# A change to a kernel

A Trainium2 kernel in raw Bass. Each change is traced through the code before it is run; then its result is given, and at the end why.

## The inputs

From the reference program:

~~~python
kernel_name = 'mk_adj_resnorm_d2_adj_r2_4f6245'
~~~

The reference program's inputs, by name, type and shape:

~~~text
x: float32 [16, 512, 256]
adj: int32 [16, 512, 512]
L0_gnn_W1: float32 [256, 512]
L0_gnn_att_src1: float32 [4, 128]
L0_gnn_att_dst1: float32 [4, 128]
L0_gnn_b1: float32 [512]
L0_gnn_W2: float32 [512, 256]
L0_gnn_att_src2: float32 [1, 256]
L0_gnn_att_dst2: float32 [1, 256]
L0_gnn_b2: float32 [256]
L1_gnn_W: float32 [256, 256]
L1_gnn_a: float32 [512, 1]
~~~

## The kernel

This version passes the check below. Parts that the changes do not touch are left out, as marked.

~~~python
from contextlib import ExitStack
import concourse.bass as bass
from concourse import mybir
P = 128
F32 = mybir.dt.float32
BF16 = mybir.dt.bfloat16
I32 = mybir.dt.int32
ALU = mybir.AluOpType
ACT = mybir.ActivationFunctionType
MASKED = -9.0e15
SLOPE = 0.2
EPS = 1e-5
LOWEST = -3.0e38
class Unit:
    def __init__(self, kind, index, per_batch, batch, parity, half):
        self.kind = kind
        self.index = index
        self.batch = batch
        self.parity = parity
        self.half = half
        self.per_batch = per_batch
        self.flow = "x" if kind == "h" else kind
    def count(self, per_unit, done):
        return self.batch * (self.per_batch * per_unit) + (self.index * per_unit + done)
def gat_kernel(nc, x, adj, W1, as1, ad1, b1, W2, as2, ad2, b2, W3, a3, out):
    B, N, D = x.shape
    HF = W1.shape[1]
    H, F = as1.shape
    NB = N // P
    KD = D // P
    KH = HF // P
    DO = W2.shape[1]
    DX = DO + 2
    FOLDS = 2 * KD * H + 2 * KH + 2 * KD + 2
    assert F == P and N == 512 and KH == H and DO == D and W3.shape[1] == DO
    with ExitStack() as ctx:
# ... lines 37 to 42 left out
        ident = sb("ident", [P, P])
# ... lines 44 to 46 left out
        w1 = sb("w1", [P, KD, HF])
        w2 = sb("w2", [P, KH, DX])
        w3 = sb("w3", [P, KD, DX])
        src1 = sb("src1", [P, KD, 97])
        dst1 = sb("dst1", [P, KD, H])
# ... lines 52 to 55 left out
        x_in = sb("x_in", [P, 2, NB, D])
# ... lines 57 to 59 left out
        val1 = sb("val1", [P, 2, NB, HF])
        col1 = sb("col1", [P, 2, NB, H])
        adj_in = sb("adj_in", [P, NB, N], I32)
        mask_n = sb("mask_n", [P, NB, N], BF16)
        x_t = sb("x_t", [P, KD, N])
        rows1 = sb("rows1", [97, N])
        row1 = sb("row1", [P, H, N])
        low1 = sb("low1", [P, H, N])
        h_t = sb("h_t", [P, KH, N])
        val2 = sb("val2", [P, NB, DX])
        val3 = sb("val3", [P, NB, DX])
        cols2 = sb("cols2", [P, NB])
        cols3 = sb("cols3", [P, NB])
        rows2 = sb("rows2", [1, N])
        rows3 = sb("rows3", [1, N])
        row2 = sb("row2", [P, N])
        row3 = sb("row3", [P, N])
        low2 = sb("low2", [P, N])
        low3 = sb("low3", [P, N])
        xb2 = sb("xb2", [P, NB, D])
        res1 = sb("res1", [P, NB, D])
        x1 = sb("x1", [P, NB, D])
        x1_t = sb("x1_t", [P, KD, N])
        act3 = sb("act3", [P, NB, D])
# ... lines 84 to 89 left out
        score = sb("score", [P, 2, NB, N])
        prob = sb("prob", [P, NB, N])
        top = sb("top", [P, 2, NB])
        zsum = sb("zsum", [P, 2, NB])
        zinv = sb("zinv", [P, 2, NB])
# ... lines 95 to 97 left out
        bT = [bank("bT0"), bank("bT1")]
        bU = [bank("bU0"), bank("bU1")]
        bG = [bank("bG0"), bank("bG1")]
        bR = bank("bR")
        bS = bank("bS")
# ... lines 103 to 112 left out
        x_loaded = [sem("x_loaded0"), sem("x_loaded1")]
        out_stored = sem("out_stored")
        mask_made = sem("mask_made")
        masks_turned = sem("masks_turned")
        masks_out = sem("masks_out")
        diag_saved = sem("diag_saved")
        mask_ready = sem("mask_ready")
        xt_turned = sem("xt_turned")
        xt_ready = sem("xt_ready")
        rows1_done = sem("rows1_done")
        cols1_done = sem("cols1_done")
        rows1_ready = sem("rows1_ready")
        row1_ready = sem("row1_ready")
        low1_ready = sem("low1_ready")
        col1_ready = sem("col1_ready")
        val1_done = sem("val1_done")
        val1_ready = sem("val1_ready")
        val2_done = sem("val2_done")
        val2_ready = sem("val2_ready")
        rows2_done = sem("rows2_done")
        rows2_ready = sem("rows2_ready")
        row2_ready = sem("row2_ready")
        low2_ready = sem("low2_ready")
        cols2_ready = sem("cols2_ready")
        val3_done = sem("val3_done")
        val3_ready = sem("val3_ready")
        rows3_done = sem("rows3_done")
        rows3_ready = sem("rows3_ready")
        row3_ready = sem("row3_ready")
        low3_ready = sem("low3_ready")
        cols3_ready = sem("cols3_ready")
        x1t_turned = sem("x1t_turned")
        x1t_ready = sem("x1t_ready")
        mask_copied = sem("mask_copied")
        diag_back = sem("diag_back")
        flows = ("x", "L2", "L3")
        leaky_ready = {f: sem(f"leaky_ready_{f}") for f in flows}
        y_ready = {f: sem(f"y_ready_{f}") for f in flows}
        e_ready = {f: sem(f"e_ready_{f}") for f in flows}
        zinv_ready = {f: sem(f"zinv_ready_{f}") for f in flows}
        scaled = {f: sem(f"scaled_{f}") for f in ("x", "L3")}
        turned = {f: sem(f"turned_{f}") for f in ("x", "L2")}
        prob_ready = {f: sem(f"prob_ready_{f}") for f in ("x", "L2")}
        att_done = {f: sem(f"att_done_{f}") for f in flows}
# ... lines 157 to 159 left out
        h_ready = sem("h_ready")
        xb2_ready = sem("xb2_ready")
        res1_ready = sem("res1_ready")
        stats1 = sem("stats1")
        moments1 = sem("moments1")
        var1 = sem("var1")
        rstd1 = sem("rstd1")
        x1_ready = sem("x1_ready")
        act3_ready = sem("act3_ready")
        leaky3_ready = sem("leaky3_ready")
        res2_ready = sem("res2_ready")
        stats2 = sem("stats2")
        moments2 = sem("moments2")
        var2 = sem("var2")
        rstd2 = sem("rstd2")
        y_out_ready = sem("y_out_ready")
# ... lines 176 to 189 stand in the diff
                body(n, n % 2, n)
            with engine.Fori(1, 1 + pairs) as pair:
                body(pair * 2 + 1, 1, None)
                body(pair * 2 + 2, 0, None)
            for n in range(3 + 2 * pairs, B + 2):
                body(n, n % 2, n)
        class At:
            def __init__(self, n_at):
                inside = n_at is None
                self.heads = inside or n_at < B
                self.tail = inside or 1 <= n_at <= B
# ... lines 201 to 208 stand in the diff
        def _(sp):
            def load(n, p, at_start):
                if not at_start:
                    sp.wait_ge(mask_made, n * NB)
                sp.dma_start(adj_in[:], adj[n].rearrange("(b p) s -> p b s", p=P)).then_inc(adj_loaded, 16)
            def load_x(n, p, waits):
                if waits:
                    sp.wait_ge(xb2_ready, n - 1)
                sp.dma_start(x_in[:, p], x[n].rearrange("(b p) f -> p b f", p=P)).then_inc(x_loaded[p], 16)
# ... lines 218 to 222 left out
            sp.dma_start(w2[:, :, 0:DO], W2.rearrange("(k p) n -> p k n", p=P)).then_inc(weights_in, 16)
            sp.dma_start(att2s, as2.to_broadcast([P, DO])).then_inc(weights_in, 16)
            sp.dma_start(att2d, ad2.to_broadcast([P, DO])).then_inc(weights_in, 16)
            sp.dma_start(w3[:, :, 0:DO], W3.rearrange("(k p) n -> p k n", p=P)).then_inc(weights_in, 16)
            sp.dma_start(att3, a3.rearrange("(o a) c -> o (a c)", o=1).to_broadcast([P, 2 * DO])).then_inc(weights_in, 16)
            sp.dma_start(bias2[:], b2.rearrange("(o a) -> o a", o=1).to_broadcast([P, DO])).then_inc(weights_in, 16)
            with nc.allow_non_contiguous_dma(reason="512 words, once"):
                sp.dma_start(bias1[:], b1.rearrange("(h p) -> p h", p=P)).then_inc(weights_in, 16)
            def body(n, p, n_at):
# ... lines 232 to 238 stand in the diff
            steps(sp, body)
            sp.wait_ge(out_stored, 16 * B)
        @block.gpsimd
        def _(pool):
            nc.gpsimd.memset(ident[:], 0.0).then_inc(const0, 1)
            nc.gpsimd.memset(off_diag[:], 1.0).then_inc(const0, 1)
            nc.gpsimd.memset(neg_half[:], -0.5).then_inc(consts, 1)
            nc.gpsimd.memset(src1[:], 0.0).then_inc(consts, 1)
# ... lines 247 to 253 left out
            def make_mask(n, at_start):
# ... lines 255 to 257 left out
                settle(pool)
                for b in range(NB):
                    nc.gpsimd.tensor_scalar(mask_n[:, b], adj_in[:, b], 0, MASKED, ALU.is_le, ALU.mult).then_inc(mask_made, 1)
            def fix_diag(n, p):
                blocks = mask_t[p][:].rearrange("p (b c) -> p b c", c=N + P)[:, :, 0:P]
                pool.wait_ge(masks_out, (n + 1) * 2)
                settle(pool)
                nc.gpsimd.tensor_copy(diag[:, p], blocks).then_inc(diag_saved, 1)
# ... lines 266 to 283 stand in the diff
                nc.gpsimd.tensor_scalar(var_eps[:, which], moments[:, which, :, 1], EPS, 1.0, ALU.add, ALU.mult).then_inc(var_sem, 1)
                pool.wait_ge(var_sem, m + 1)
# ... lines 286 to 309 stand in the diff
                        pool.wait_ge(res1_ready, (n - 1) * NB)
# ... lines 311 to 320 stand in the diff
                    nc.gpsimd.tensor_copy(mask3[:, 0:NB * N], mask_t[q][:, 0:NB * N]).then_inc(mask_copied, 1)
                    pool.wait_ge(mask_copied, n)
# ... lines 323 to 351 stand in the diff
                            dd = 2 * g + d
# ... lines 353 to 386 stand in the diff
                        pe.wait_ge(evacuated, m * NB + b - 1)
                    else:
                        pe.wait_ge(before[0], before[1] + b)
                    for k in range(K):
                        if b == 0:
                            pe.wait_ge(ready, m * K + k + 1)
                        ins = nc.tensor.matmul(bG[b % 2][:, 0:DX], values_t[:, k, b * P:(b + 1) * P], weight[:, k],
                                               start=(k == 0), stop=(k == K - 1))
                    ins.then_inc(done, 1)
                pe.wait_ge(rows_free[0], rows_free[1])
                for b in range(NB):
                    pe.wait_ge(evacuated, m * NB + b + 1)
                    ins = nc.tensor.transpose(bR[0:1, b * P:(b + 1) * P], values[:, b, DO:DO + 1], ident[:])
                ins.then_inc(rows_done, 1)
            def turn(u, free):
                for s in range(NB):
# ... lines 403 to 407 left out
                    for d in range(NB):
# ... lines 409 to 413 left out
                        ins = nc.tensor.transpose(bT[s % 2][:, d * P:(d + 1) * P],
                                                  score[:, u.half, d, s * P:(s + 1) * P], ident[:])
                    ins.then_inc(turned[u.flow], 1)
            def attend_head(u):
                to = bU[u.index % 2]
                for s in range(NB):
                    pe.wait_ge(prob_ready["x"], u.count(NB, s + 1))
                    ins = nc.tensor.matmul(to[:], val1[:, u.parity, s, u.index * P:(u.index + 1) * P], prob[:, s],
                                           start=(s == 0), stop=(s == NB - 1))
                ins.then_inc(att_done["x"], 1)
            def attend_tail(u, left, right):
                for g in range(2):
                    for d in range(2 * g, 2 * g + 2):
                        for s in range(NB):
                            ins = nc.tensor.matmul(bU[g][:, (d % 2) * DO:(d % 2 + 1) * DO],
                                                   left[:, s, d * P:(d + 1) * P], right[:, s, 0:DO],
                                                   start=(s == 0), stop=(s == NB - 1))
# ... lines 431 to 511 stand in the diff
                                     scale=-1.0).then_inc(elu_r_ready, 1)
                act.wait_ge(elu_r_ready, u.count(1, 1))
                if not (isinstance(u.batch, int) and u.batch == 0 and u.index == 0):
                    act.wait_ge(h_ready, u.count(1, 0))
                nc.scalar.activation(elu_e[:], elu_r[:], ACT.Exp, scale=-1.0).then_inc(elu_e_ready, 1)
            def prepare_masks(n, p):
                for g in range(2):
                    act.wait_ge(masks_turned, n * 2 + g + 1)
                    nc.scalar.copy(mask_t[p][:, 2 * g * N:2 * (g + 1) * N], bG[g][:].bitcast(BF16)).then_inc(masks_out, 1)
            def prepare_x(n):
                for k in range(KD):
                    act.wait_ge(xt_turned, n * KD + k + 1)
                    nc.scalar.copy(x_t[:, k], bG[k][:]).then_inc(xt_ready, 1)
            def prepare_rows(n, first):
                act.wait_ge(rows1_done, n + 1)
                if not first:
                    act.wait_ge(row1_ready, n * H)
                nc.scalar.copy(rows1[:], bR[0:97, :]).then_inc(rows1_ready, 1)
            def values_out(m, done, values, ready):
# ... lines 531 to 554 stand in the diff
                    values_out(n - 1, val2_done, val2, val2_ready)
                    act.wait_ge(rows2_done, n)
                    if at.old:
# ... lines 558 to 588 stand in the diff
            dve.wait_ge(weights_in, 160)
            dve.wait_ge(consts, 5)
            def fold(w, a, to):
                nc.vector.tensor_tensor_reduce(junk[:, 0:w.shape[-1]], w, a, 1.0, 0.0, ALU.mult, ALU.add, to).then_inc(folded, 1)
# ... lines 593 to 595 left out
            for k in range(KD):
# ... lines 597 to 600 left out
            for k in range(KH):
                fold(w2[:, k, 0:DO], att2s, w2[:, k, DO:DO + 1])
                fold(w2[:, k, 0:DO], att2d, w2[:, k, DO + 1:DO + 2])
            for k in range(KD):
                fold(w3[:, k, 0:DO], att3[:, 0:DO], w3[:, k, DO:DO + 1])
                fold(w3[:, k, 0:DO], att3[:, DO:2 * DO], w3[:, k, DO + 1:DO + 2])
            nc.vector.tensor_scalar(bias1_neg[:], bias1[:], -1.0, None, ALU.mult).then_inc(folded, 1)
            nc.vector.tensor_scalar(bias1_one[:], bias1[:], 1.0, None, ALU.add).then_inc(folded, 1)
            def col1_out(n, p):
# ... lines 610 to 619 stand in the diff
                        .then_inc(leaky_ready[u.flow], 1)
                def add_mask(b):
                    mask = (mask3 if u.kind == "L3" else mask_t[u.parity])[:, b * N:(b + 1) * N]
                    dve.wait_ge(leaky_ready[u.flow], u.count(NB, b + 1))
                    settle(dve)
                    nc.vector.tensor_tensor_reduce(score[:, u.half, b], mask, score[:, u.half, b], -1.0, -LOWEST,
                                                   ALU.add, ALU.min, top[:, u.half, b:b + 1]).then_inc(y_ready[u.flow], 1)
                leaky(0)
                for b in range(1, NB):
                    leaky(b)
                    add_mask(b - 1)
                add_mask(NB - 1)
            def invert(u):
                dve.wait_ge(e_ready[u.flow], u.count(NB, NB))
                nc.vector.reciprocal(zinv[:, u.half], zsum[:, u.half]).then_inc(zinv_ready[u.flow], 1)
                dve.wait_ge(zinv_ready[u.flow], u.count(1, 1))
            def scale_head(u):
                invert(u)
                for b in range(NB):
                    nc.vector.tensor_scalar(score[:, u.half, b], score[:, u.half, b], zinv[:, u.half, b:b + 1], None,
                                            ALU.mult).then_inc(scaled["x"], 1)
            def elu_out(u):
                k = u.index
                dve.wait_ge(elu_e_ready, u.count(1, 1))
                nc.vector.scalar_tensor_tensor(elu_p[:], bU[k % 2][:], bias1_one[:, k:k + 1], elu_e[:], ALU.add, ALU.max)\
                    .then_inc(elu_p_ready, 1)
                dve.wait_ge(elu_p_ready, u.count(1, 1))
                nc.vector.tensor_scalar(h_t[:, k], elu_p[:], -1.0, None, ALU.add).then_inc(h_ready, 1)
            def norm_stats(m, which, res, stats_sem, moments_sem):
                for b in range(NB):
                    nc.vector.bn_stats(stats[:, which, b], res[:, b]).then_inc(stats_sem, 1)
                for b in range(NB):
                    dve.wait_ge(stats_sem, m * NB + b + 1)
                    settle(dve)
                    nc.vector.bn_aggr(moments[:, which, b], stats[:, which, b]).then_inc(moments_sem, 1)
            def norm_out(m, which, res, rstd_sem, to, done):
                dve.wait_ge(rstd_sem, m + 1)
                for b in range(NB):
# ... lines 658 to 677 stand in the diff
                        cut = act3[:, 2 * g:2 * g + 2].rearrange("p b f -> p (b f)")
                        nc.vector.tensor_tensor(cut, bU[g][:], cut, ALU.max).then_inc(leaky3_ready, 1)
                    dve.wait_ge(leaky3_ready, (n - 1) * 2)
                    nc.vector.tensor_tensor(res2[:].rearrange("p b f -> p (b f)"), act3[:].rearrange("p b f -> p (b f)"),
# ... lines 682 to 717 stand in the diff
                        dve.wait_ge(att_done["L2"], (n - 1) * 2 + b // 2 + 1)
                        nc.vector.scalar_tensor_tensor(res1[:, b], bU[b // 2][:, (b % 2) * DO:(b % 2 + 1) * DO],
                                                       zinv[:, l2.half, b:b + 1], xb2[:, b], ALU.mult, ALU.add)\
                            .then_inc(res1_ready, 1)
# ... lines 722 to 760 stand in the diff
def kernel(**inputs):
    import numpy as _np
    import concourse.bacc as _bacc
# ... lines 764 to 776 left out
~~~

## The check

Each version is built for the chip and then run in the instruction-level simulator with its race detector on. The run must end, and the outputs must be finite and agree with the reference within bounds. A version can fail by a data race, a semaphore race, a deadlock, NaN or inf, wrong values, a read of memory that it has not written, or a refusal by the build. The simulator fills memory that was never written with NaN and refuses most reads of bytes that still belong to an earlier tile.

## Change 1, to the kernel above

~~~diff
--- before.py
+++ after.py
@@ -176,14 +176,9 @@
         def settle(engine):
             engine.nop(nofuse=True)
         def plan(n, p):
-            h = [Unit("h", k, H, n, p, (0, 1, 1, 0)[k]) for k in range(H)]
-            l2 = Unit("L2", 0, 1, n - 1, 1 - p, 0)
-            l3 = Unit("L3", 0, 1, n - 1, 1 - p, 1)
-            l3_before = Unit("L3", 0, 1, n - 2, p, 1)
-            return [(h[0], l3_before), (h[1], h[0]), (l2, h[1]), (h[2], l2), (h[3], h[2]), (l3, h[3])]
-        def runs(u, n_at):
-            lag = {"h": 0, "L2": 1, "L3": 1}[u.kind]
-            return n_at is None or 0 <= n_at - lag < B
+            h = [Unit("h", k, H, n, p, (0, 0, 0, 1)[k]) for k in range(H)]
+            h3_before = Unit("h", H - 1, H, n - 1, 1 - p, 1)
+            return h3_before, h, Unit("L2", 0, 1, n - 1, 1 - p, 1), Unit("L3", 0, 1, n - 2, p, 1)
         def steps(engine, body):
             pairs = (B - 4) // 2
             for n in range(0, 3):
@@ -201,8 +196,6 @@
                 self.old = inside or 2 <= n_at
                 self.older = inside or 3 <= n_at
                 self.prepare = inside or n_at + 1 < B
-                self.first = n_at == 0
-                self.second = n_at == 1
                 self.num = n_at
         block = ctx.enter_context(nc.Block())
         @block.sync
@@ -232,7 +225,7 @@
                 at = At(n_at)
                 if at.prepare:
                     load(n + 1, 1 - p, False)
-                    load_x(n + 1, 1 - p, not at.first)
+                    load_x(n + 1, 1 - p, at.tail)
                 if at.old:
                     sp.wait_ge(y_out_ready, (n - 1) * NB)
                     sp.dma_start(out[n - 2].rearrange("(b p) f -> p b f", p=P), y_out[:]).then_inc(out_stored, 16)
@@ -266,18 +259,28 @@
                 pool.wait_ge(diag_saved, n + 1)
                 for b in range(NB):
                     nc.gpsimd.tensor_tensor(blocks[:, b], blocks[:, b], off_diag[:], ALU.mult).then_inc(mask_ready, 1)
-            def spread_rows(n, at_start):
-                pool.wait_ge(rows1_ready, n + 1)
                 pool.wait_ge(mask_ready, (n + 1) * NB)
-                for h in range(H):
-                    if not at_start:
-                        pool.wait_ge(y_ready["x"], ((n - 1) * H + h + 1) * NB)
-                    settle(pool)
-                    nc.gpsimd.partition_broadcast(row1[:, h], rows1[32 * h:32 * h + 1, :], P).then_inc(row1_ready, 1)
-                    pool.wait_ge(row1_ready, n * H + h + 1)
-                    settle(pool)
-                    nc.gpsimd.tensor_scalar(low1[:, h], row1[:, h], SLOPE, 1.0, ALU.mult, ALU.mult).then_inc(low1_ready, 1)
-                    pool.wait_ge(low1_ready, n * H + h + 1)
+            def spread_row(n, h, at_start):
+                if h == 0:
+                    pool.wait_ge(rows1_ready, n + 1)
+                if not at_start:
+                    pool.wait_ge(y_ready["x"], ((n - 1) * H + h + 1) * NB)
+                settle(pool)
+                nc.gpsimd.partition_broadcast(row1[:, h], rows1[32 * h:32 * h + 1, :], P).then_inc(row1_ready, 1)
+                pool.wait_ge(row1_ready, n * H + h + 1)
+                settle(pool)
+                nc.gpsimd.tensor_scalar(low1[:, h], row1[:, h], SLOPE, 1.0, ALU.mult, ALU.mult).then_inc(low1_ready, 1)
+                pool.wait_ge(low1_ready, n * H + h + 1)
+            def spread_tail(m, rows_ready, rows, row, row_sem, low, low_sem, kind, waits):
+                pool.wait_ge(rows_ready, m + 1)
+                if waits:
+                    pool.wait_ge(y_ready[kind], m * NB)
+                settle(pool)
+                nc.gpsimd.partition_broadcast(row[:], rows[:], P).then_inc(row_sem, 1)
+                pool.wait_ge(row_sem, m + 1)
+                settle(pool)
+                nc.gpsimd.tensor_scalar(low[:], row[:], SLOPE, 1.0, ALU.mult, ALU.mult).then_inc(low_sem, 1)
+                pool.wait_ge(low_sem, m + 1)
             def norm_scale(m, which, moments_sem, var_sem, rstd_sem, dve_done, waits):
                 pool.wait_ge(moments_sem, (m + 1) * NB)
                 settle(pool)
@@ -286,24 +289,15 @@
                 if waits:
                     pool.wait_ge(dve_done, m * NB)
                 nc.gpsimd.tensor_tensor(rstd[:, which], var_eps[:, which], neg_half[:], ALU.pow).then_inc(rstd_sem, 1)
+                pool.wait_ge(rstd_sem, m + 1)
             make_mask(0, True)
+            for h in range(H):
+                spread_row(0, h, True)
             fix_diag(0, 0)
-            spread_rows(0, True)
             def body(n, p, n_at):
                 at = At(n_at)
                 q = 1 - p
-                if at.old:
-                    norm_scale(n - 2, 1, moments2, var2, rstd2, y_out_ready, at.older)
-                if at.tail:
-                    pool.wait_ge(rows2_ready, n)
-                    if at.old:
-                        pool.wait_ge(y_ready["L2"], (n - 1) * NB)
-                        pool.wait_ge(rstd2, n - 1)
-                    settle(pool)
-                    nc.gpsimd.partition_broadcast(row2[:], rows2[:], P).then_inc(row2_ready, 1)
-                    pool.wait_ge(row2_ready, n)
-                    settle(pool)
-                    nc.gpsimd.tensor_scalar(low2[:], row2[:], SLOPE, 1.0, ALU.mult, ALU.mult).then_inc(low2_ready, 1)
+                if at.tail:
                     pool.wait_ge(x_loaded[q], (n - (1 + q)) * 8 + 16)
                     pool.wait_ge(weights_in, 160)
                     if at.old:
@@ -311,10 +305,14 @@
                     for b in range(NB):
                         ins = nc.gpsimd.tensor_tensor(xb2[:, b], x_in[:, q, b], bias2[:], ALU.add)
                     ins.then_inc(xb2_ready, 1)
+                    pool.wait_ge(xb2_ready, n)
+                if at.old:
+                    spread_tail(n - 2, rows3_ready, rows3, row3, row3_ready, low3, low3_ready, "L3", at.older)
+                if at.tail:
+                    spread_tail(n - 1, rows2_ready, rows2, row2, row2_ready, low2, low2_ready, "L2", at.old)
                 if at.prepare:
                     make_mask(n + 1, False)
                 if at.tail:
-                    norm_scale(n - 1, 0, moments1, var1, rstd1, x1_ready, at.old)
                     if at.old:
                         pool.wait_ge(y_ready["L3"], (n - 1) * NB)
                     settle(pool)
@@ -323,29 +321,56 @@
                     settle(pool)
                     nc.gpsimd.tensor_copy(mask3[:].rearrange("p (b c) -> p b c", c=N + P)[:, :, 0:P],
                                           diag[:, q]).then_inc(diag_back, 1)
-                    pool.wait_ge(y_ready["L2"], n * NB)
-                    pool.wait_ge(rows3_ready, n)
                     pool.wait_ge(diag_back, n)
-                    if at.old:
-                        pool.wait_ge(y_ready["L3"], (n - 1) * NB)
-                    settle(pool)
-                    nc.gpsimd.partition_broadcast(row3[:], rows3[:], P).then_inc(row3_ready, 1)
-                    pool.wait_ge(row3_ready, n)
-                    settle(pool)
-                    nc.gpsimd.tensor_scalar(low3[:], row3[:], SLOPE, 1.0, ALU.mult, ALU.mult).then_inc(low3_ready, 1)
-                if at.prepare:
+                if at.old:
+                    norm_scale(n - 2, 1, moments2, var2, rstd2, y_out_ready, at.older)
+                if at.prepare:
+                    pool.wait_ge(mask_made, (n + 2) * NB)
+                    spread_row(n + 1, 0, False)
+                    spread_row(n + 1, 1, False)
                     fix_diag(n + 1, q)
-                    spread_rows(n + 1, False)
+                    spread_row(n + 1, 2, False)
+                if at.tail:
+                    norm_scale(n - 1, 0, moments1, var1, rstd1, x1_ready, at.old)
+                if at.prepare:
+                    spread_row(n + 1, 3, False)
             steps(pool, body)
         @block.tensor
         def _(pe):
-            def prepare(n, p, first, tail):
+            def turn_x(n, p, before):
+                pe.wait_ge(x_loaded[p], (n - p) * 8 + 16)
+                for k in range(KD):
+                    if before:
+                        pe.wait_ge(before[0], before[1] + k)
+                    for b in range(NB):
+                        ins = nc.tensor.transpose(bG[k][:, b * P:(b + 1) * P], x_in[:, p, b, k * P:(k + 1) * P], ident[:])
+                    ins.then_inc(xt_turned, 1)
+            def scores_1(n, before):
+                pe.wait_ge(xt_ready, (n + 1) * KD)
+                if before:
+                    pe.wait_ge(before[0], before[1])
+                for k in range(KD):
+                    ins = nc.tensor.matmul(bR[0:97, :], src1[:, k], x_t[:, k], start=(k == 0), stop=(k == KD - 1))
+                ins.then_inc(rows1_done, 1)
+                if before:
+                    pe.wait_ge(col1_ready, n)
+                for b in range(NB):
+                    for k in range(KD):
+                        ins = nc.tensor.matmul(bS[:, b * H:(b + 1) * H], x_t[:, k, b * P:(b + 1) * P], dst1[:, k],
+                                               start=(k == 0), stop=(k == KD - 1))
+                ins.then_inc(cols1_done, 1)
+            def values_1(n, blocks):
+                for b in blocks:
+                    if b >= 2:
+                        pe.wait_ge(masks_out, n * 2 + b - 1)
+                    for k in range(KD):
+                        ins = nc.tensor.matmul(bG[b % 2][:], x_t[:, k, b * P:(b + 1) * P], w1[:, k],
+                                               start=(k == 0), stop=(k == KD - 1))
+                    ins.then_inc(val1_done, 1)
+            def turn_masks(n):
                 pe.wait_ge(mask_made, (n + 1) * NB)
                 for g in range(2):
-                    if tail:
-                        pe.wait_ge(val3_ready, (n - 1) * NB - 1 + g)
-                    elif not first:
-                        pe.wait_ge(val1_ready, n * NB - 1 + g)
+                    pe.wait_ge(val1_ready, n * NB + g + 1)
                     to = bG[g][:].bitcast(BF16)
                     for d in range(2):
                         for s in range(NB):
@@ -353,34 +378,6 @@
                             ins = nc.tensor.transpose(to[:, d * N + s * P:d * N + (s + 1) * P],
                                                       mask_n[:, s, dd * P:(dd + 1) * P], ident_b[:])
                     ins.then_inc(masks_turned, 1)
-                pe.wait_ge(x_loaded[p], (n - p) * 8 + 16)
-                for k in range(KD):
-                    pe.wait_ge(masks_out, n * 2 + k + 1)
-                    for b in range(NB):
-                        ins = nc.tensor.transpose(bG[k][:, b * P:(b + 1) * P], x_in[:, p, b, k * P:(k + 1) * P], ident[:])
-                    ins.then_inc(xt_turned, 1)
-                pe.wait_ge(xt_ready, (n + 1) * KD)
-                if tail:
-                    pe.wait_ge(rows3_ready, n - 1)
-                elif not first:
-                    pe.wait_ge(rows1_ready, n)
-                for k in range(KD):
-                    ins = nc.tensor.matmul(bR[0:97, :], src1[:, k], x_t[:, k], start=(k == 0), stop=(k == KD - 1))
-                ins.then_inc(rows1_done, 1)
-                if not first:
-                    pe.wait_ge(col1_ready, n)
-                for b in range(NB):
-                    for k in range(KD):
-                        ins = nc.tensor.matmul(bS[:, b * H:(b + 1) * H], x_t[:, k, b * P:(b + 1) * P], dst1[:, k],
-                                               start=(k == 0), stop=(k == KD - 1))
-                ins.then_inc(cols1_done, 1)
-                for b in range(NB):
-                    if b >= 2:
-                        pe.wait_ge(val1_ready, n * NB + b - 1)
-                    for k in range(KD):
-                        ins = nc.tensor.matmul(bG[b % 2][:], x_t[:, k, b * P:(b + 1) * P], w1[:, k],
-                                               start=(k == 0), stop=(k == KD - 1))
-                    ins.then_inc(val1_done, 1)
             def project(m, values_t, ready, weight, K, done, evacuated, before, rows_done, rows_free, values):
                 for b in range(NB):
                     if b >= 2:
@@ -431,81 +428,106 @@
                     ins.then_inc(att_done[u.flow], 1)
             pe.wait_ge(consts, 5)
             pe.wait_ge(folded, FOLDS)
-            prepare(0, 0, True, False)
+            turn_x(0, 0, None)
+            scores_1(0, None)
+            values_1(0, (0, 1))
+            turn_masks(0)
+            values_1(0, (2, 3))
             def body(n, p, n_at):
                 at = At(n_at)
                 q = 1 - p
-                units = plan(n, p)
-                h = [units[0][0], units[1][0], units[3][0], units[4][0]]
-                l2, l3, l3_before = units[2][0], units[5][0], units[0][1]
-                if at.old:
-                    pe.wait_ge(scaled["L3"], l3_before.count(NB, NB))
+                h3_before, h, l2, l3 = plan(n, p)
+                if at.old:
+                    for k in range(KD):
+                        if at.heads:
+                            pe.wait_ge(val1_ready, (n + 1) * NB - 1 + k)
+                        else:
+                            pe.wait_ge(val2_ready, (n - 1) * NB - 1 + k)
+                        for b in range(NB):
+                            if k == 0:
+                                pe.wait_ge(x1_ready, (n - 2) * NB + b + 1)
+                            ins = nc.tensor.transpose(bG[k][:, b * P:(b + 1) * P], x1[:, b, k * P:(k + 1) * P], ident[:])
+                        ins.then_inc(x1t_turned, 1)
+                if at.tail:
+                    turn(h3_before, (prob_ready["x"], h3_before.count(NB, 0) - 1))
+                if at.old:
+                    project(n - 2, x1_t, x1t_ready, w3, KD, val3_done, val3_ready, (x1t_ready, (n - 2) * KD + 1),
+                            rows3_done, (rows1_ready, n + 1) if at.heads else (rows2_ready, n - 1), val3)
+                if at.tail:
+                    if at.old:
+                        pe.wait_ge(res1_ready, (n - 1) * NB)
+                    else:
+                        pe.wait_ge(h_ready, (n - 1) * H + 2)
+                    attend_head(h3_before)
+                if at.heads:
+                    turn(h[0], (prob_ready["x"], h[0].count(NB, 0) - 1) if at.tail else None)
+                if at.tail:
+                    project(n - 1, h_t, h_ready, w2, KH, val2_done, val2_ready,
+                            (val3_ready, (n - 1) * NB - 1) if at.old else (val1_ready, (n + 1) * NB - 1),
+                            rows2_done, (rows3_ready, n - 1) if at.old else (rows1_ready, n + 1), val2)
+                if at.heads:
                     if at.tail:
+                        pe.wait_ge(h_ready, (n - 1) * H + 3)
+                    pe.wait_ge(val1_ready, (n + 1) * NB)
+                    attend_head(h[0])
+                if at.prepare:
+                    turn_x(n + 1, q, (val2_ready, n * NB - 1) if at.tail else (val1_ready, (n + 1) * NB - 1))
+                if at.old:
+                    pe.wait_ge(scaled["L3"], l3.count(NB, NB))
+                    if at.heads:
+                        pe.wait_ge(h_ready, n * H + 1)
+                    elif at.tail:
                         pe.wait_ge(h_ready, n * H)
                     else:
                         pe.wait_ge(res1_ready, (n - 1) * NB)
-                    attend_tail(l3_before, score[:, l3_before.half], val3)
-                if at.tail:
-                    before = (val1_ready, (n + 1) * NB - 1) if at.heads else (val3_ready, (n - 1) * NB - 1)
-                    rows_free = (rows1_ready, n + 1) if at.heads else (rows3_ready, n - 1)
-                    project(n - 1, h_t, h_ready, w2, KH, val2_done, val2_ready, before, rows2_done, rows_free, val2)
-                if at.heads:
-                    turn(h[0], None if at.first else (prob_ready["x"], h[0].batch * (H * NB) - 1))
-                    pe.wait_ge(val1_ready, (n + 1) * NB)
+                    attend_tail(l3, score[:, l3.half], val3)
+                if at.prepare:
+                    scores_1(n + 1, (rows2_ready, n) if at.tail else (rows1_ready, n + 1))
+                if at.heads:
+                    turn(h[1], (prob_ready["x"], h[1].count(NB, 0) - 1))
+                if at.prepare:
+                    values_1(n + 1, (0, 1))
+                if at.heads:
                     if at.old:
                         pe.wait_ge(leaky3_ready, (n - 1) * 2)
-                    elif at.second:
+                    elif at.tail:
                         pe.wait_ge(h_ready, n * H)
-                    attend_head(h[0])
-                    turn(h[1], (prob_ready["x"], h[0].count(NB, NB) - 1))
                     attend_head(h[1])
                 if at.tail:
                     turn(l2, (prob_ready["x"], h[1].count(NB, NB) - 1) if at.heads else
-                         (prob_ready["x"], n * (H * NB) - 1))
+                         (prob_ready["x"], h3_before.count(NB, NB) - 1))
+                if at.prepare:
+                    turn_masks(n + 1)
+                if at.tail:
                     pe.wait_ge(prob_ready["L2"], l2.count(NB, NB))
                     if at.heads:
                         pe.wait_ge(h_ready, n * H + 2)
-                    elif at.old:
+                    else:
                         pe.wait_ge(leaky3_ready, (n - 1) * 2)
                     attend_tail(l2, prob, val2)
                 if at.heads:
                     turn(h[2], (prob_ready["L2"], l2.count(NB, NB) - 1) if at.tail else
-                         (prob_ready["x"], h[1].count(NB, NB) - 1))
+                         (prob_ready["x"], h[2].count(NB, 0) - 1))
+                if at.prepare:
+                    values_1(n + 1, (2, 3))
+                if at.heads:
                     if at.tail:
                         pe.wait_ge(res1_ready, n * NB)
                     else:
                         pe.wait_ge(h_ready, n * H + 1)
                     attend_head(h[2])
-                if at.tail:
-                    for k in range(KD):
-                        pe.wait_ge(val2_ready, n * NB - 1 + k)
-                        for b in range(NB):
-                            if k == 0:
-                                pe.wait_ge(x1_ready, (n - 1) * NB + b + 1)
-                            ins = nc.tensor.transpose(bG[k][:, b * P:(b + 1) * P], x1[:, b, k * P:(k + 1) * P], ident[:])
-                        ins.then_inc(x1t_turned, 1)
-                    project(n - 1, x1_t, x1t_ready, w3, KD, val3_done, val3_ready, (x1t_ready, (n - 1) * KD + 1),
-                            rows3_done, (rows2_ready, n), val3)
-                if at.prepare:
-                    prepare(n + 1, q, False, at.tail)
-                if at.heads:
-                    turn(h[3], (prob_ready["x"], h[2].count(NB, NB) - 1))
-                    if not at.tail:
-                        pe.wait_ge(h_ready, n * H + 2)
-                    attend_head(h[3])
             steps(pe, body)
         @block.scalar
         def _(act):
-            def slot(front, back):
-                for b in range(NB):
-                    if back:
-                        act.wait_ge(turned[back.flow], back.count(NB, b + 1))
-                        nc.scalar.copy(prob[:, b], bT[b % 2][:]).then_inc(prob_ready[back.flow], 1)
-                    if front:
-                        i = front.half
-                        act.wait_ge(y_ready[front.flow], front.count(NB, b + 1))
-                        nc.scalar.activation(score[:, i, b], score[:, i, b], ACT.Exp, bias=top[:, i, b:b + 1], scale=-1.0,
-                                             accum_out=zsum[:, i, b:b + 1]).then_inc(e_ready[front.flow], 1)
+            def prob_out(u):
+                for s in range(NB):
+                    act.wait_ge(turned[u.flow], u.count(NB, s + 1))
+                    nc.scalar.copy(prob[:, s], bT[s % 2][:]).then_inc(prob_ready[u.flow], 1)
+            def exps(u):
+                for b in range(NB):
+                    act.wait_ge(y_ready[u.flow], u.count(NB, b + 1))
+                    nc.scalar.activation(score[:, u.half, b], score[:, u.half, b], ACT.Exp, bias=top[:, u.half, b:b + 1],
+                                         scale=-1.0, accum_out=zsum[:, u.half, b:b + 1]).then_inc(e_ready[u.flow], 1)
             def elu(u):
                 act.wait_ge(att_done["x"], u.count(1, 1))
                 nc.scalar.activation(elu_r[:], bU[u.index % 2][:], ACT.Relu, bias=bias1_neg[:, u.index:u.index + 1],
@@ -531,24 +553,42 @@
                 for b in range(NB):
                     act.wait_ge(done, m * NB + b + 1)
                     nc.scalar.copy(values[:, b], bG[b % 2][:, 0:DX]).then_inc(ready, 1)
+            def val1_out(n, p, blocks):
+                for b in blocks:
+                    act.wait_ge(val1_done, n * NB + b + 1)
+                    nc.scalar.copy(val1[:, p, b], bG[b % 2][:]).then_inc(val1_ready, 1)
             act.wait_ge(folded, FOLDS)
-            prepare_masks(0, 0)
             prepare_x(0)
             prepare_rows(0, True)
+            val1_out(0, 0, (0, 1))
+            prepare_masks(0, 0)
+            val1_out(0, 0, (2, 3))
             def body(n, p, n_at):
                 at = At(n_at)
                 q = 1 - p
-                units = plan(n, p)
-                h = [units[0][0], units[1][0], units[3][0], units[4][0]]
-                l2, l3, l3_before = units[2][0], units[5][0], units[0][1]
-                slot(h[0] if at.heads else None, None)
+                h3_before, h, l2, l3 = plan(n, p)
+                if at.old:
+                    for k in range(KD):
+                        act.wait_ge(x1t_turned, (n - 2) * KD + k + 1)
+                        nc.scalar.copy(x1_t[:, k], bG[k][:]).then_inc(x1t_ready, 1)
+                if at.tail:
+                    prob_out(h3_before)
                 if at.old:
                     if at.older:
-                        act.wait_ge(res2_ready, n - 2)
-                    for g in range(2):
-                        act.wait_ge(att_done["L3"], l3_before.count(2, g + 1))
-                        nc.scalar.activation(act3[:, 2 * g:2 * g + 2].rearrange("p b f -> p (b f)"), bU[g][:], ACT.Copy,
-                                             scale=SLOPE).then_inc(act3_ready, 1)
+                        act.wait_ge(att_done["L3"], (n - 2) * 2)
+                    values_out(n - 2, val3_done, val3, val3_ready)
+                    act.wait_ge(rows3_done, n - 1)
+                    if at.older:
+                        act.wait_ge(row3_ready, n - 2)
+                    nc.scalar.copy(rows3[:], bR[0:1, :]).then_inc(rows3_ready, 1)
+                if at.heads:
+                    exps(h[0])
+                if at.tail:
+                    elu(h3_before)
+                if at.heads:
+                    prob_out(h[0])
+                if at.old:
+                    exps(l3)
                 if at.tail:
                     if at.old:
                         act.wait_ge(att_done["L2"], (n - 1) * 2)
@@ -558,31 +598,43 @@
                         act.wait_ge(row2_ready, n - 1)
                     nc.scalar.copy(rows2[:], bR[0:1, :]).then_inc(rows2_ready, 1)
                 if at.heads:
-                    slot(h[1], h[0])
                     elu(h[0])
-                slot(l2 if at.tail else None, h[1] if at.heads else None)
+                if at.prepare:
+                    prepare_x(n + 1)
+                if at.heads:
+                    exps(h[1])
+                if at.old:
+                    if at.older:
+                        act.wait_ge(res2_ready, n - 2)
+                    for g in range(2):
+                        act.wait_ge(att_done["L3"], l3.count(2, g + 1))
+                        nc.scalar.activation(act3[:, 2 * g:2 * g + 2].rearrange("p b f -> p (b f)"), bU[g][:], ACT.Copy,
+                                             scale=SLOPE).then_inc(act3_ready, 1)
+                if at.prepare:
+                    prepare_rows(n + 1, False)
+                if at.heads:
+                    prob_out(h[1])
+                if at.prepare:
+                    val1_out(n + 1, q, (0, 1))
+                if at.tail:
+                    exps(l2)
                 if at.heads:
                     elu(h[1])
-                slot(h[2] if at.heads else None, l2 if at.tail else None)
-                if at.heads:
-                    slot(h[3], h[2])
-                    elu(h[2])
-                if at.tail:
-                    values_out(n - 1, val3_done, val3, val3_ready)
-                    act.wait_ge(rows3_done, n)
-                    if at.old:
-                        act.wait_ge(row3_ready, n - 1)
-                    nc.scalar.copy(rows3[:], bR[0:1, :]).then_inc(rows3_ready, 1)
+                if at.tail:
+                    prob_out(l2)
                 if at.prepare:
                     if at.tail:
                         act.wait_ge(y_ready["L2"], n * NB)
                         act.wait_ge(diag_back, n)
                     prepare_masks(n + 1, q)
-                    prepare_x(n + 1)
-                    prepare_rows(n + 1, False)
-                slot(l3 if at.tail else None, h[3] if at.heads else None)
-                if at.heads:
-                    elu(h[3])
+                if at.heads:
+                    exps(h[2])
+                    prob_out(h[2])
+                if at.prepare:
+                    val1_out(n + 1, q, (2, 3))
+                if at.heads:
+                    exps(h[3])
+                    elu(h[2])
             steps(act, body)
         @block.vector
         def _(dve):
@@ -610,10 +662,6 @@
                 dve.wait_ge(cols1_done, n + 1)
                 nc.vector.tensor_scalar(col1[:, p].rearrange("p b h -> p (b h)"), bS[:, 0:NB * H], SLOPE - 1, None,
                                         ALU.mult).then_inc(col1_ready, 1)
-            def val1_out(n, p):
-                for b in range(NB):
-                    dve.wait_ge(val1_done, n * NB + b + 1)
-                    nc.vector.tensor_copy(val1[:, p, b], bG[b % 2][:]).then_inc(val1_ready, 1)
             def front(u, row, low, col):
                 def leaky(b):
                     nc.vector.scalar_tensor_tensor(score[:, u.half, b], low, col(b), row, ALU.add, ALU.max)\
@@ -658,20 +706,55 @@
                     nc.vector.tensor_scalar(to[:, b], res[:, b], moments[:, which, b, 0:1], rstd[:, which, b:b + 1],
                                             ALU.subtract, ALU.mult).then_inc(done, 1)
             col1_out(0, 0)
-            val1_out(0, 0)
             def body(n, p, n_at):
                 at = At(n_at)
                 q = 1 - p
-                units = plan(n, p)
-                h = [units[0][0], units[1][0], units[3][0], units[4][0]]
-                l2, l3, l3_before = units[2][0], units[5][0], units[0][1]
+                h3_before, h, l2, l3 = plan(n, p)
                 def front_head(u):
                     dve.wait_ge(low1_ready, u.count(1, 1))
                     front(u, row1[:, u.index], low1[:, u.index], lambda b: col1[:, u.parity, b, u.index:u.index + 1])
+                def front_tail(u, low_sem, ready, values, cols, cols_sem, row, low):
+                    dve.wait_ge(low_sem, u.batch + 1)
+                    dve.wait_ge(ready, u.count(NB, NB))
+                    nc.vector.tensor_scalar(cols[:], values[:, :, DO + 1], SLOPE - 1, None, ALU.mult).then_inc(cols_sem, 1)
+                    dve.wait_ge(cols_sem, u.batch + 1)
+                    front(u, row[:], low[:], lambda b: cols[:, b:b + 1])
+                if at.tail:
+                    scale_head(h3_before)
                 if at.heads:
                     dve.wait_ge(mask_ready, (n + 1) * NB)
                     dve.wait_ge(col1_ready, n + 1)
+                    if at.tail:
+                        dve.wait_ge(turned["x"], h3_before.count(NB, 0))
                     front_head(h[0])
+                if at.tail:
+                    elu_out(h3_before)
+                if at.heads:
+                    scale_head(h[0])
+                if at.old:
+                    if at.tail:
+                        dve.wait_ge(turned["x"], h3_before.count(NB, NB))
+                    else:
+                        dve.wait_ge(turned["L2"], (n - 1) * NB)
+                    dve.wait_ge(diag_back, n - 1)
+                    front_tail(l3, low3_ready, val3_ready, val3, cols3, cols3_ready, row3, low3)
+                if at.heads:
+                    if at.tail:
+                        dve.wait_ge(val2_done, n * NB)
+                    elu_out(h[0])
+                if at.old:
+                    invert(l3)
+                    dve.wait_ge(rows3_done, n - 1)
+                    for b in range(NB):
+                        nc.vector.tensor_scalar(val3[:, b, 0:DO], val3[:, b, 0:DO], zinv[:, l3.half, b:b + 1], None,
+                                                ALU.mult).then_inc(scaled["L3"], 1)
+                if at.heads:
+                    dve.wait_ge(turned["x"], h[0].count(NB, NB))
+                    front_head(h[1])
+                if at.prepare:
+                    col1_out(n + 1, q)
+                if at.heads:
+                    scale_head(h[1])
                 if at.old:
                     for g in range(2):
                         dve.wait_ge(act3_ready, (n - 2) * 2 + g + 1)
@@ -682,36 +765,24 @@
                                             x1[:].rearrange("p b f -> p (b f)"), ALU.add).then_inc(res2_ready, 1)
                     dve.wait_ge(res2_ready, n - 1)
                     norm_stats(n - 2, 1, res2, stats2, moments2)
-                if at.heads:
-                    scale_head(h[0])
+                if at.tail:
+                    if at.old:
+                        dve.wait_ge(att_done["L3"], (n - 1) * 2)
+                    else:
+                        dve.wait_ge(turned["x"], h3_before.count(NB, NB))
+                    front_tail(l2, low2_ready, val2_ready, val2, cols2, cols2_ready, row2, low2)
                 if at.old:
                     if at.older:
                         dve.wait_ge(out_stored, (n - 2) * 16)
                     norm_out(n - 2, 1, res2, rstd2, y_out, y_out_ready)
                 if at.heads:
-                    if at.old:
-                        dve.wait_ge(att_done["L3"], (n - 1) * 2)
-                    elif at.second:
-                        dve.wait_ge(att_done["x"], n * H)
-                    front_head(h[1])
-                    scale_head(h[1])
-                    if not at.first:
-                        dve.wait_ge(val2_done, n * NB)
-                    elu_out(h[0])
-                if at.tail:
-                    dve.wait_ge(low2_ready, n)
-                    dve.wait_ge(val2_ready, n * NB)
-                    nc.vector.tensor_scalar(cols2[:], val2[:, :, DO + 1], SLOPE - 1, None, ALU.mult).then_inc(cols2_ready, 1)
-                    dve.wait_ge(cols2_ready, n)
-                    if at.heads:
-                        dve.wait_ge(turned["x"], h[0].count(NB, NB))
-                    front(l2, row2[:], low2[:], lambda b: cols2[:, b:b + 1])
+                    elu_out(h[1])
+                if at.tail:
                     invert(l2)
-                if at.heads:
-                    elu_out(h[1])
                 if at.heads:
                     dve.wait_ge(turned["x"], h[1].count(NB, NB))
                     front_head(h[2])
+                    scale_head(h[2])
                 if at.tail:
                     dve.wait_ge(xb2_ready, n)
                     for b in range(NB):
@@ -722,39 +793,15 @@
                     dve.wait_ge(res1_ready, n * NB)
                     norm_stats(n - 1, 0, res1, stats1, moments1)
                 if at.heads:
-                    scale_head(h[2])
-                if at.tail:
-                    norm_out(n - 1, 0, res1, rstd1, x1, x1_ready)
-                if at.heads:
                     if at.tail:
                         dve.wait_ge(turned["L2"], l2.count(NB, NB))
                     front_head(h[3])
                 if at.tail:
-                    for k in range(KD):
-                        dve.wait_ge(x1t_turned, (n - 1) * KD + k + 1)
-                        nc.vector.tensor_copy(x1_t[:, k], bG[k][:]).then_inc(x1t_ready, 1)
-                if at.heads:
-                    scale_head(h[3])
+                    if at.old:
+                        dve.wait_ge(x1t_turned, (n - 1) * KD)
+                    norm_out(n - 1, 0, res1, rstd1, x1, x1_ready)
+                if at.heads:
                     elu_out(h[2])
-                if at.prepare:
-                    col1_out(n + 1, q)
-                    val1_out(n + 1, q)
-                if at.tail:
-                    dve.wait_ge(diag_back, n)
-                    dve.wait_ge(low3_ready, n)
-                    dve.wait_ge(val3_ready, n * NB)
-                    nc.vector.tensor_scalar(cols3[:], val3[:, :, DO + 1], SLOPE - 1, None, ALU.mult).then_inc(cols3_ready, 1)
-                    dve.wait_ge(cols3_ready, n)
-                    if at.heads:
-                        dve.wait_ge(turned["x"], h[2].count(NB, NB))
-                    front(l3, row3[:], low3[:], lambda b: cols3[:, b:b + 1])
-                    invert(l3)
-                    dve.wait_ge(rows3_done, n)
-                    for b in range(NB):
-                        nc.vector.tensor_scalar(val3[:, b, 0:DO], val3[:, b, 0:DO], zinv[:, l3.half, b:b + 1], None,
-                                                ALU.mult).then_inc(scaled["L3"], 1)
-                if at.heads:
-                    elu_out(h[3])
             steps(dve, body)
 _INS = ['x', 'adj', 'L0_gnn_W1', 'L0_gnn_att_src1', 'L0_gnn_att_dst1', 'L0_gnn_b1', 'L0_gnn_W2', 'L0_gnn_att_src2',
         'L0_gnn_att_dst2', 'L0_gnn_b2', 'L1_gnn_W', 'L1_gnn_a']
~~~

### Trace

1. Hunks in order.
 - `plan`: halves become (0,0,0,1). L2 and L3 use half 1, L3 has batch n-2, and `h3_before` is new.
 - `At` loses `first` and `second`. SP `load_x` waits when `at.tail`.
 - Pool: `spread_row` per head, new `spread_tail`, `norm_scale` waits on `rstd_sem`, body reordered (`row1`, `low1`, `row2/3`, `low2/3`, `mask3`, `xb2`).
 - PE: `prepare` is split into `turn_x`, `scores_1`, `values_1`, `turn_masks`. The body is reordered over bG, bR, bS, bT, bU.
 - ACT: `slot` becomes `prob_out` and `exps`. `val1_out` and the `x1_t` copies move here from DVE.
 - DVE: `front_tail` is new, with new waits on `score` halves and `x1`.

2. Trips. n=0 has heads and prepare only; n=1 adds tail; n=2 adds old; n=3 adds older. Loop trips have everything. n=B-1 drops prepare, n=B drops heads, n=B+1 keeps only old and older. In the loop n is at most 2·pairs+2 ≤ B-2, so `prepare` is valid there.

3. SP. `load_x(n+1, q, at.tail)` waits `xb2_ready` for n. The bytes hold batch n-1, whose `xb2` add is the nth. At n=0, x_in[1] is fresh. Closed.

4. bG, PE's busiest pair. Setup: `turn_x`, then `scores_1` waits xt_ready 2, values 0,1, masks wait val1_ready 1 and 2, values 2,3 wait masks_out 1 and 2. Trip n=5, NB=4, KD=2: the x1 transposes wait val1_ready 23 and 24 (batch 5 gives 21..24). `project(3)` waits x1t_ready 7+b, that is 7 and 8. `project(4)` waits val3_ready 15+b, the last two of batch 3. `turn_x(6)` waits val2_ready 19 and 20. `values_1(6,(0,1))` follows xt_ready 14. `turn_masks(6)` waits val1_ready 25 and 26, then values 2,3 wait masks_out 13 and 14. At n=B the previous user is batch B-2's L2 projection, and `val2_ready, (n-1)*NB-1+k` names it. Each count fits.

5. bR and bS. Order is rows3 (free by rows1_ready n+1), rows2 (rows3_ready n-1), rows1 of n+1 (rows2_ready n). For n=B the first wait is rows2_ready B-1, and body B-1 has no `scores_1`, so that is the last user. bS waits col1_ready n+1 inside `scores_1(n+1)`. No overlap.

6. bU, order h3_before(1), h0(0), L3(both), h1(1), L2(both), h2(0). Can h3_before overwrite an unread L2 group? res1_ready (n-1)*NB covers batch n-2; at n=1, h_ready 2 covers h1. h0 waits (n-1)*H+3, which is h2 of n-1. L3 waits n*H+1, covering h3_before and h0. h1 waits leaky3_ready (n-1)*2, L2 waits h_ready n*H+2, h2 waits res1_ready n*NB. For n=B+1 L3 waits res1_ready B*NB. All banks are drained first.

7. bT and `prob`. The free counts name the preceding turn: h3_before follows h2, h0 follows h3_before (`h[0].count(NB,0) - 1`), h1 follows h0, L2 follows h1, h2 follows L2. The head of `turn` is left out, but the argument form is unchanged. `prob_out(u)` writes after `turned`, and on PE each turn comes after the previous user's attend; the Trainium skill's tensor engine page says matmuls complete in program order. Closed.

8. `score` halves. Half 0: front h0 waits `turned["x"]` at h3_before.count(NB,0), all of h2; h1 waits turned h0; h2 waits turned h1. Half 1: h3_before, L3, L2, h3. L3 waits h3_before turned (L2 turned at n=B+1), L2 waits att_done L3 (n-1)*2, h3 waits turned L2. L3 is the left operand straight from `score`, so att_done is the right release. `top`, `zsum` and `zinv` follow the same chain, with L2's zinv read by res1 on DVE before h3's invert.

9. Moved data. `val1` parity q is rewritten by ACT after val1_done of n+1; its reader, attend_head(h3_before) of n-1, is earlier on PE. `x_t` is rewritten after xt_turned, behind values 2,3. `x1_t` is rewritten after x1t_turned, behind the prior `project`. `x1` is rewritten by `norm_out` after x1t_turned (n-1)*KD. Is the DVE read of `x1` in res2 ordered after its own write, now that the x1_t copy left DVE? act3_ready implies att_done L3, which follows PE's x1_ready waits. It is.

10. Masks. `mask3` made in body n serves L3 in body n+1, which waits diag_back n. Its rewrite waits y_ready L3 (n-1)*NB, the L3 front of the same body. `prepare_masks(n+1,q)` waits y_ready L2 n*NB and diag_back n, after every reader of mask_t[q]. `diag[:, q]` is rewritten by `fix_diag` after diag_back. front h0 waits mask_ready (n+1)*NB.

11. Rows. `rows1` is rewritten after row1_ready (n+1)*H, which body n-1's last `spread_row` reaches. `spread_row(n+1,h)` waits y_ready of head h of n. `spread_tail` waits m*NB of its own kind. Each reader is covered, and pool now waits low_sem too.

12. Deadlock, middle trip. ACT copies x1_t, prob_out(h3_before), val3, rows3; PE needs only earlier work and DVE's first scale. exps(h0) gets y from front h0, whose low1 is from body n-1. elu(h3_before) gets att_done behind the prior body's res1. DVE then does scale h0 and L3 front; low3 needs rows3_ready, already issued. ACT exps(l3) precedes values_out of L2: PE blocks in `project(n-1)` at b=2 until ACT reaches it. Does DVE need val2 before y of L3? No, `val2_done` comes after that front, so exps(l3) proceeds.

13. Continuing: elu(h0), prepare_x, exps(h1), act3 (scaled L3 and h_ready n*H+1 are done), prepare_rows. DVE's col1_out needs scores_1, which PE issues before turn(h1). leaky3 follows scale h1 and act3 is past, freeing attend h1. L2 front has low2 early; norm_out 2 needs rstd2, and pool reaches it after y L3. prepare_masks precedes prob_out(h2) as turn_masks precedes turn(h2). rstd1 needs y of h2, masks_out and moments1; spread_row 3 needs y of h3; both y counts and moments1 come earlier on DVE. No cycle. In n=B and B+1 the head steps drop out on all engines together.

14. Legality and same-engine reads. The moved copies are fp32 PSUM to SBUF on ScalarE, which it may read. GpSimd touches only SBUF. `front_tail` waits cols_sem before the scalar pointer is read; invert waits zinv_ready; elu waits elu_r_ready. Each semaphore still has one incrementing engine. Nothing opens.

15. Forecast: no fault found. The riskiest new access is half 1 of `score` shared by h3, L3 and L2, closed by `dve.wait_ge(att_done["L3"], (n - 1) * 2)` and the turned waits. The left-out heads of `turn` and `make_mask` remain a small risk. A pass is expected.

Verdict before the run: it passes the check (chance of passing: 88 in 100).

### Result

The version passed the check.

## Why change 1 passed

A near version failed with a data race:

~~~text
RaceCondition: Single-core race (core 0)
READ(col1) without proper synchronization with prior op WRITE(col1) which is DVE instruction #59, but this READ is only synchronized with DVE instructions through #58.
Prior Instruction I-4050 : DVE TensorScalarPtr wait:S[cols1_done]>=1 out=[dt.float32@col1_set:[[32, 128], [1, 16]]] in=[dt.float32@bS_set:[[512, 128], [1, 16]], -0.8] op0=AluOpType.mult reverse0=False op1=AluOpType.bypass reverse1=False apply_transpose=False is_tensor_scalar_addr=False is_scalar_tensor_tensor=False is_tensor_tensor_scan=False negate_second_output=False  update:S[col1_ready]++1
[cut]
~~~

From that version to this one:

~~~diff
--- before.py
+++ after.py
@@ -724,4 +724,5 @@
                 if at.heads:
                     dve.wait_ge(mask_ready, (n + 1) * NB)
+                    dve.wait_ge(col1_ready, n + 1)
                     if at.tail:
                         dve.wait_ge(turned["x"], h3_before.count(NB, 0))
~~~

The easiest break is a read after write on one engine. `col1_out(0, 0)` writes `col1` on DVE, and the first `front_head(h[0])` passes `col1[:, u.parity, b, u.index:u.index + 1]` as a per-partition scalar. With `val1_out(0, 0)` gone from DVE and no `at.tail` steps at n = 0, the two stand close together. Neither `low1_ready` nor `mask_ready` depends on that write. The line that orders them is `dve.wait_ge(col1_ready, n + 1)`, 1 at n = 0; it stood in the kernel before the change too.

The near version lacks only that line. Its message names the write waiting `S[cols1_done]>=1` and updating `S[col1_ready]++1` as DVE #59, with the read synchronized through #58 only. The reader is cut, so it is likely the first `scalar_tensor_tensor`; the cover through #58 likely comes from the `folded` waits on PE.

The rule is in the message and in the Trainium skill's VectorE page: DVE order and its DRAIN do not make a same-engine read-after-write safe, and a stale per-partition scalar was measured on trn2. The near version on a chip: not run.

Elsewhere, recounted waits hold the shared places, such as `att_done["L3"]` for half 1 of `score` and `leaky3_ready` for bU.

The trace in hindsight. The forecast was right. Steps 4 to 8 decided it: the recounted waits agree, such as val1_ready 23 and 24, val3_ready 15 and 16, and masks_out 13 and 14 in trip n = 5. The gap is in step 14, which lists `cols_sem`, `zinv_ready` and `elu_r_ready` for same-engine reads but omits `col1`; step 10 names only `mask_ready` before the h0 front, and step 5 treats `col1_ready` only as the release of bS. The wait that the near version lacked was therefore never tested. Step 7 rests on the left-out loop of `turn`, and step 15 leaves `make_mask` open; the pass settles both doubts for the simulator only.

To carry over. When a change shortens the setup or reorders work on VectorE, check that each per-partition scalar written by an earlier VectorE instruction is still covered by a wait or an explicit drain before it is read, first of all on the trip where the optional steps between them are absent.
